# A change to a kernel

A Trainium2 kernel in raw Bass. Each change is traced through the code before it is run; then its result is given, and at the end why.

## The inputs

The reference program's inputs, by name, type and shape:

~~~text
x: float32 [128, 32, 512]
cond_128: float32 [128, 128]
fside_S_0: float32 [32]
L0_cond_W0: float32 [128, 128]
L0_cond_b0: float32 [128]
L0_cond_W1: float32 [128, 128]
L0_cond_b1: float32 [128]
L0_cond_W2: float32 [128, 8]
L0_cond_b2: float32 [8]
L0_cond_weight: float32 [8, 32, 32, 1]
L0_cond_bias_k: float32 [8, 32]
L0_ffn_A: float32 [4, 16, 512]
L0_ffn_B: float32 [4, 512, 16]
L0_ffn_Wr: float32 [4, 512]
L1_cond_weight: float32 [32, 8, 9]
L1_cond_c_weight: float32 [32, 128]
L1_ffn_weight: float32 [512, 512]
L1_ffn_lora_A: float32 [8, 512, 16]
L1_ffn_lora_B: float32 [8, 16, 512]
L1_ffn_gw1: float32 [32, 512]
L1_ffn_gb1: float32 [32]
L1_ffn_ln_gamma: float32 [32]
L1_ffn_ln_beta: float32 [32]
L1_ffn_gw2: float32 [8, 32]
L1_ffn_gb2: float32 [8]
~~~

## The kernel

This version passes the check below. Parts that the changes do not touch are left out, as marked.

~~~python
import concourse.bass as bass
from concourse import mybir
from contextlib import ExitStack
def adaln_ffn_kernel(nc: bass.Bass, x, cond, fside, w0, b0, w1, b1, w2, b2, mixw, mixb, ffa, ffb, ffr,
                     convw, ctxw, wmain, lora_a, lora_b, gw1, gb1, gamma, beta, gw2, gb2, out):
    fp32 = mybir.dt.float32
    fp32r = mybir.dt.float32r
    ALU = mybir.AluOpType
    ACT = mybir.ActivationFunctionType
    AXX = mybir.AxisListType.X
    P = 128
    NB, C, H = x.shape
    K0 = mixw.shape[0]
    E0, R0 = ffa.shape[0], ffa.shape[1]
    ER0 = E0 * R0
    UC = ER0 + E0
    SCALE0 = 16.0 / float(R0) ** 0.5
    E1, R1 = lora_a.shape[0], lora_a.shape[2]
# ... lines 19 to 24 stand in the diff
    ALPHA = 1.0 / R1
    EPS = 1e-05
    BT = P // C
    NT = 4
    NS = NB // (BT * NT)
    Q = 4
    M = H // Q
    HC = H // P
    SH = 3
    ST = NT * H
# ... lines 35 to 37 left out
    with ctx:
        def sb(name, shape, dt=fp32):
            return ctx.enter_context(nc.sbuf_tensor(name, shape, dt))
        def sem(name):
            return ctx.enter_context(nc.semaphore(name))
        def row(v, axis, n):
            v = v.unsqueeze(axis)
            shape = list(v.shape)
            shape[axis] = n
            return v.broadcast_to(shape)
        def wait(eng, s, value):
            if not isinstance(value, int) or value > 0:
                eng.wait_ge(s, value)
        y_all = sb("y_all", [P, NS * ST])
# ... lines 52 to 59 stand in the diff
        o1 = [sb(f"o1_{i}", [P, Q, BT, C]) for i in range(2)]
        o1h = [sb(f"o1h{i}", [P, Q, P], fp32r) for i in range(2)]
        o1l = [sb(f"o1l{i}", [P, Q, P], fp32r) for i in range(2)]
# ... lines 63 to 67 left out
        b_hi = sb("b_hi", [P, H], fp32r)
        b_lo = sb("b_lo", [P, H], fp32r)
        ga = sb("ga", [P, Q, GC])
        cw = sb("cw", [P, SH, Q, C])
        lb_hi = sb("lb_hi", [P, H], fp32r)
        lb_lo = sb("lb_lo", [P, H], fp32r)
        gw2bd = sb("gw2bd", [P, NT, E1])
# ... lines 75 to 82 left out
        hs = sb("hs", [P, NT, G1])
        ha = sb("ha", [P, NT, G1])
        hb = sb("hb", [P, NT, G1])
        hr = sb("hr", [P, NT, G1])
        hT = sb("hT", [P, P])
        gb1_b = sb("gb1_b", [P, G1])
        gamma_b = sb("gamma_b", [P, G1])
        beta_b = sb("beta_b", [P, G1])
        gb2_b = sb("gb2_b", [P, E1])
        repmask = sb("repmask", [P, BT])
        upper = sb("upper", [P, E1, E1])
        sel0 = sb("sel0", [P, E0])
        sel1 = sb("sel1", [P, 2, E1])
        mhalf = sb("mhalf", [P, NT])
        small = sb("small", [P, 24, NT])
        sc0 = sb("sc0", [P, 8, NT, E0])
        pair0 = sb("pair0", [P, 2, NT, E0, E0])
# ... lines 100 to 106 stand in the diff
        at = [2 * ST]
        def early(parts, shape):
            n = 1
            for d in shape:
                n *= d
            a = y_all[0:parts, at[0]:at[0] + n]
            at[0] += n
            assert at[0] <= NS * ST
            if len(shape) == 1:
                return a
            names = "abcd"[:len(shape)]
            return a.rearrange(f"p ({' '.join(names)}) -> p {' '.join(names)}",
                               **{k: d for k, d in zip(names[1:], shape[1:])})
        wn = early(P, [HC, H])
# ... lines 121 to 154 left out
        ps_t = pb("ps_t")
        ps_v = pb("ps_v")
        ps_d = [pb("ps_d0"), pb("ps_d1")]
        ps_c = pb("ps_c")
        ps_g = pb("ps_g")
# ... lines 160 to 163 left out
        s_ld = {n: sem(f"ld_{n}") for n in ("cond", "w0", "w1", "w2", "b0", "b1", "b2", "side", "aw", "mixw", "mixb", "bn", "w", "gate", "ctx", "conv",
                                            "lora", "lora_a", "rows")}
# ... lines 166 to 169 left out
        names = ("condT", "pm", "h1", "ctxT", "b", "h2", "gw1", "att", "ctx", "rs", "attT", "mix0", "mix1")
        s_sp = {n: sem(f"setup_ps_{n}") for n in names}
        s_ss = {n: sem(f"setup_sb_{n}") for n in names}
        s_wps, s_whi, s_wlo = sem("w_ps"), sem("w_hi"), sem("w_lo")
        s_mps, s_msa, s_msd = sem("mix_ps"), sem("mix_copied_act"), sem("mix_copied_dve")
# ... lines 175 to 180 stand in the diff
        s_up, s_u = sem("u_ps"), sem("u_copied")
        s_bd, s_vb = sem("mixbd_ready"), sem("vbias_ready")
        s_vp, s_v = sem("v_ps"), sem("v_ready")
        s_df0, s_ex0 = sem("gate0_shifted"), sem("gate0_exp")
        s_c0 = sem("gate0_chain")
        s_gm, s_gtp, s_gt = sem("gm_ready"), sem("gmT_ps"), sem("gmT_copied")
        s_dp, s_x1 = sem("delta_ps"), sem("x1_ready")
        s_xpd, s_xpa, s_xph = sem("xp_dve"), sem("xp_act"), sem("xp_first_half")
# ... lines 189 to 195 stand in the diff
        s_rp, s_r = sem("router_ps"), sem("router_read")
        s_df1, s_ex1 = sem("gate1_shifted"), sem("gate1_exp")
# ... lines 198 to 202 left out
        s_lp, s_yo = sem("lora_ps"), [sem(f"out_ready{i}") for i in range(NT)]
        s_out = [[sem(f"out_stored{i}_{t}") for t in range(NT)] for i in range(2)]
# ... lines 205 to 212 stand in the diff
        ps_w = [ps_a[0], ps_a[1], ps_d[0], ps_d[1]]
        MG = C // 4
        GWC = NT * UC
        ps_m = [ps_c, ps_g, ps_d[0], ps_d[1]]
        def chain(eng, s, base):
            n = [0]
            def link(ins, now=True):
                n[0] += 1
                ins.then_inc(s, 1)
                if now:
                    eng.wait_ge(s, base + n[0])
            return link, n
        def shifted(i, u, into, first=0, tiles=NT):
            b, q = i // Q, i % Q
            return (into[C * q:C * q + C, b, first:first + tiles, 1:M + 1],
                    y_all[C * b:C * b + C, bass.ds(u * ST + first * H, tiles * H)]
# ... lines 229 to 234 stand in the diff
            with eng.Fori(1, NS // 2 - 1) as k:
                step(k * 2, 0, k)
# ... lines 237 to 239 left out
        def has(s, ahead):
            return not isinstance(s, int) or 0 <= s + ahead < NS
        def at_step(s, n):
            return isinstance(s, int) and s == n
        def upto(count, most):
            return min(count, most) if isinstance(count, int) else count
        block = ctx.enter_context(nc.Block())
        @block.sync
        def _(sp):
# ... lines 249 to 255 left out
            sp.dma_start(mbn, row(mixb, 1, BT)).then_inc(s_ld["mixb"], 16)
# ... lines 257 to 263 left out
            sp.dma_start(gw1n, gw1).then_inc(s_ld["gate"], 16)
            sp.dma_start(gw2n, row(gw2, 1, NT)).then_inc(s_ld["gate"], 16)
# ... lines 266 to 268 left out
            for e in range(E1):
                sp.dma_start(ga[:, :, G1 + e * R1:G1 + (e + 1) * R1],
                             lora_a[e].rearrange("(m q) r -> m q r", q=Q)).then_inc(s_ld["lora_a"], 16)
            wait(sp, s_cbias, 16)
            sp.dma_start(bias[0][:, :, :, :].rearrange("p t b c -> p (t b c)"),
                         cbias[0:NT * P].partition_broadcast(P)).then_inc(s_bias[0], 16)
            def step(s, par, k):
                if has(s, 0) and has(s, 2):
                    wait(sp, s_x1, s * NT + NT)
                    sp.dma_start(xs[par][:, :, :],
                                 x_v[bass.ds(s + 2, 1)].rearrange("s p t h -> p (s t) h")).then_inc(s_x[par], 16)
                if has(s, 0) and has(s, 1):
                    wait(sp, s_o1, s * NT)
# ... lines 282 to 295 left out
        def _(pool):
# ... lines 297 to 300 left out
            pool.memset(upper[:, :, :], 1.0).then_inc(s_id, 1)
# ... lines 302 to 313 left out
            pool.affine_select(out=upper[:, :, :], in_=upper[:, :, :], compare_op=ALU.is_gt, fill=0.0, base=0,
                               pattern=[[-1, E1], [1, E1]], channel_multiplier=0).then_inc(s_const, 1)
# ... lines 316 to 330 left out
            pool.memset(gw2bd[:, :, :], 0.0).then_inc(s_zero, 1)
            def mixing(u):
                wait(pool, s_vp, u)
                pool.tensor_tensor(
                    mixbd[:, :, :, :],
                    mix_all[:, :, bass.ds(u * (NT * BT), NT * BT)].rearrange("p o (t r) -> p t r o", r=BT),
                    row(row(repmask[:, :], 1, NT), 3, C), ALU.mult).then_inc(s_bd, 1)
                if isinstance(u, int) and u == 0:
                    pool.wait_ge(s_ss["rs"], 1)
                wait(pool, s_v, u)
                pool.tensor_tensor(vb[:, :, :], row(mixbias[:, bass.ds(u * NT, NT)], 2, UC),
                                   row(rs[:, :], 1, NT), ALU.mult).then_inc(s_vb, 1)
            def rstd(u):
                pool.wait_ge(s_var, u + 1)
                pool.tensor_tensor(small[:, 16, :], small[:, 15, :], mhalf[:, :], ALU.pow).then_inc(s_rstd, 1)
            pool.wait_ge(s_ld["bn"], 16 * E0)
            pool.tensor_copy(bn2, row(bn, 2, 2)).then_inc(s_bn, 1)
            for d, src in ((gb1_b, gb1), (gamma_b, gamma), (beta_b, beta), (gb2_b, gb2)):
# ... lines 349 to 351 left out
            pool.wait_ge(s_msd, MG // 2)
            pool.wait_ge(s_mbsb, 1)
# ... lines 354 to 369 stand in the diff
                wait(pool, s_ltp, u - 1)
                pool.tensor_tensor(
                    ltw[buffer].rearrange("p (t e r) -> p t e r", t=NT, e=E1),
                    tmp_all[:, bass.ds(u * (NT * ER1), NT * ER1)].rearrange("p (t e r) -> p t e r", t=NT, e=E1),
                    row(wst_all[:, bass.ds(u * NT, NT), 0, :], 3, R1), ALU.mult).then_inc(s_lt, 1)
            def split(s, par, k):
                if has(s, 2):
                    weigh(s + 2, par)
                if has(s, 0) and has(s, 1):
                    pool.wait_ge(s_lth, s + 2)
                    wait(pool, s_lp, s * NT)
                    pool.tensor_tensor(lt_lo[1 - par][:, :], lt[1 - par][:, :], lt_hi[1 - par][:, :].bitcast(fp32),
                                       ALU.subtract).then_inc(s_ltl, 1)
            steps(pool, split, -1, NS - 1)
        @block.scalar
        def _(act):
            act.dma_start(b0c, b0.rearrange("(p a) -> p a", a=1)).then_inc(s_ld["b0"], 16)
            act.dma_start(b1c, b1.rearrange("(p a) -> p a", a=1)).then_inc(s_ld["b1"], 16)
            def x_transposed(u, tiles=range(NT)):
                for t in tiles:
                    act.wait_ge(s_xtp, u * NT + t + 1)
                    if t == 0:
                        wait(act, s_up, u)
                    nc.scalar.activation(xT[:, t, :, :].rearrange("p c m -> p (c m)"), ps_a[t % 2][:, :],
                                         ACT.Copy).then_inc(s_xt, 1)
            def u_out(u):
                act.wait_ge(s_up, u + 1)
                wait(act, s_vp, u)
                nc.scalar.activation(u_sb[:, :, :].rearrange("p t c -> p (t c)"), ps_a[0][:, 0:NT * UC],
                                     ACT.Copy).then_inc(s_u, 1)
# ... lines 400 to 404 left out
            nc.scalar.activation(h1, ps_t[:, 0:P], ACT.Gelu, bias=b0c).then_inc(s_ss["h1"], 1)
            act.wait_ge(s_sp["h2"], 1)
            act.wait_ge(s_ld["b1"], 16)
            nc.scalar.activation(h2, ps_t[:, 0:P], ACT.Gelu, bias=b1c).then_inc(s_ss["h2"], 1)
            act.wait_ge(s_attd, 1)
            nc.scalar.activation(atte, att, ACT.Exp).then_inc(s_atte, 1)
            x_transposed(0, (0, 1))
            act.wait_ge(s_sp["mix0"], 1)
            nc.scalar.activation(mixn[:, 0:C // 2, :, :],
                                 row(ps_d[0][:, :].rearrange("p (o i) -> p o i", i=C), 2, BT), ACT.Copy)\
              .then_inc(s_ss["mix0"], 1)
            for g in range(0, MG, 2):
                act.wait_ge(s_mps, g + 1)
                nc.scalar.activation(mix_all[:, 4 * g:4 * g + 4, :].rearrange("p o b -> p (o b)"),
                                     ps_m[g % 4][:, :], ACT.Copy).then_inc(s_msa, 1)
                if g == 2:
                    x_transposed(0, (2, 3))
            u_out(0)
            x_transposed(1, (0, 1))
            gate0_exp(0)
            x_transposed(1, (2, 3))
            act.wait_ge(s_ss["ctx"], 1)
# ... lines 427 to 433 stand in the diff
                def o_hi(t):
                    act.wait_ge(s_o1, s * NT + t + 1)
                    wait(act, s_mp, s * NT + max(t - 1, 0))
# ... lines 437 to 447 stand in the diff
                        to, source = shifted(i, s + 1, xp[1 - par], first, tiles)
                        last = nc.scalar.activation(to, source, ACT.Copy)
                    return last
                def gm_out():
                    act.wait_ge(s_gtp, s + 2)
                    wait(act, s_dp, (s + 1) * NT)
                    nc.scalar.activation(gmT[:, :], ps_t[:, :], ACT.Copy).then_inc(s_gt, 1)
                def gate1_exp():
                    act.wait_ge(s_df1, s)
                    nc.scalar.activation(sc1[:, 2, :, :], sc1[:, 1, :, :], ACT.Exp).then_inc(s_ex1, 1)
                if at_step(s, -1):
                    gm_out()
                    u_out(1)
                    act.wait_ge(s_x1, 2)
# ... lines 462 to 467 stand in the diff
                if at_step(s, 0):
                    w_hi(2)
# ... lines 470 to 476 stand in the diff
                else:
                    if has(s, 1):
# ... lines 479 to 491 stand in the diff
                    act.wait_ge(s_x1, (s + 1) * NT + NT)
                    wait(act, s_cp, s * NT)
                    copies(3, 8)
                if has(s, 0):
# ... lines 496 to 503 stand in the diff
                    u_out(s + 2)
                if at_step(s, NS - 1):
                    ga_out(2)
                    o_hi(2)
                    ga_out(3)
                    o_hi(3)
                    return
                if has(s, 0):
                    o_hi(2)
# ... lines 513 to 523 stand in the diff
                if has(s, 1):
                    act.wait_ge(s_ltp, s + 2)
                    wait(act, s_lp, s * NT)
                    wait(act, s_ltl, s - 1)
                    last = nc.scalar.activation(lt_hi[1 - par][:, :], ps_a[1 - par][:, :], ACT.Copy)
                    if has(s, 0):
                        last = nc.scalar.activation(lt[1 - par][:, :], ps_a[1 - par][:, :], ACT.Copy)
# ... lines 531 to 533 left out
        def _(dve):
            link, n = chain(dve, s_sd, 0)
            V = nc.vector
            qm = "p (m q) -> p q m"
            mq = "p (q m) -> p q m"
            def gates0(u):
# ... lines 540 to 542 left out
                V.tensor_tensor(v[:, :, :], ps_v[:, 0:NT * UC].rearrange("p (t c) -> p t c", t=NT), vb[:, :, :],
                                ALU.add).then_inc(s_v, 1)
                dve.wait_ge(s_v, u + 1)
                lg = v[:, :, ER0:UC]
                link(V.reduce_max(small[:, 0, :], lg, AXX))
                V.tensor_tensor(sc0[:, 0, :, :], lg, row(small[:, 0, :], 2, E0), ALU.subtract).then_inc(s_df0, 1)
# ... lines 549 to 563 left out
                wait(dve, s_gtp, u)
                link(V.tensor_copy(gms[:, :, 0, :].bitcast(fp32r), gm[:, :, :]))
                V.tensor_tensor(gms[:, :, 1, :], gm[:, :, :], gms[:, :, 0, :], ALU.subtract).then_inc(s_gm, 1)
# ... lines 567 to 570 left out
            V.tensor_copy(condT, ps_c[:, 0:P]).then_inc(s_ss["condT"], 1)
# ... lines 572 to 575 left out
            V.tensor_scalar(att, att, sm[:, 0:1], None, ALU.subtract).then_inc(s_attd, 1)
# ... lines 577 to 579 left out
            V.tensor_scalar(att, atte, sm[:, 2:3], None, ALU.mult).then_inc(s_ss["att"], 1)
            dve.wait_ge(s_sp["attT"], 1)
            V.tensor_copy(attT, ps_v[0:K0, 0:P]).then_inc(s_ss["attT"], 1)
# ... lines 583 to 593 left out
            V.tensor_copy(pm[:, :, :].rearrange("p c u -> p (c u)"), ps_c[:, 0:HC * UC]).then_inc(s_ss["pm"], 1)
            dve.wait_ge(s_sp["mix1"], 1)
            V.tensor_copy(mixn[:, C // 2:C, :, :], row(ps_d[1][:, :].rearrange("p (o i) -> p o i", i=C), 2, BT))\
             .then_inc(s_ss["mix1"], 1)
# ... lines 598 to 606 left out
            dve.wait_ge(s_sp["gw1"], 1)
# ... lines 608 to 610 left out
            V.tensor_copy(ga[:, :, 0:G1], ps_v[:, GWC:GWC + Q * G1].rearrange("p (q g) -> p q g", q=Q))\
             .then_inc(s_ss["gw1"], 1)
            dve.wait_ge(s_sp["b"], 1)
            link(V.tensor_copy(b_hi[:, :].rearrange(mq, q=Q), ps_t[:, :].rearrange(qm, q=Q)))
            V.tensor_tensor(b_lo[:, :].rearrange(mq, q=Q), ps_t[:, :].rearrange(qm, q=Q),
                            b_hi[:, :].bitcast(fp32).rearrange(mq, q=Q), ALU.subtract).then_inc(s_ss["b"], 1)
            dve.wait_ge(s_ld["lora"], 16)
            link(V.tensor_copy(lb_hi[:, :].rearrange(mq, q=Q), lbn.rearrange(qm, q=Q)))
            V.tensor_tensor(lb_lo[:, :].rearrange(mq, q=Q), lbn.rearrange(qm, q=Q),
                            lb_hi[:, :].bitcast(fp32).rearrange(mq, q=Q), ALU.subtract).then_inc(s_lb, 1)
            dve.wait_ge(s_sp["rs"], 1)
            V.tensor_copy(rs[:, :], ps_c[:, 0:UC]).then_inc(s_ss["rs"], 1)
            dve.wait_ge(s_sp["ctxT"], 1)
            V.tensor_copy(ctxT, ps_g[:, 0:C]).then_inc(s_ss["ctxT"], 1)
            gates0(0)
            dve.wait_ge(s_sp["ctx"], 1)
            dve.wait_ge(s_ld["side"], 16)
# ... lines 628 to 653 stand in the diff
                    chosen.then_inc(s_cnt, 1)
                    dve.wait_ge(s_cnt, 1)
                else:
                    link(chosen)
                    link(V.reduce_sum(cnt1[:, :, :], oh[:, :, :, :].rearrange("p t c e -> p c e t"), AXX), False)
                dve.wait_ge(s_ex1, u + 1)
                link(V.tensor_tensor(exs1[:, :, :, :], row(sc1[:, 2], 2, 2), oh[:, :, :, :], ALU.mult))
                if not at_step(u, NS - 1):
                    link(V.tensor_tensor(cnt[:, :, :], cnt[:, :, :], cnt1[:, :, :], ALU.add), False)
                exf = exs1[:, :, :, :].rearrange("p t c e -> p t (c e)")
                link(V.reduce_sum(small[:, 5, :], exf, AXX))
                link(V.reciprocal(small[:, 6, :], small[:, 5, :]))
                link(V.scalar_tensor_tensor(
# ... lines 667 to 676 stand in the diff
                    V.tensor_tensor(o1[t % 2][:, :, :, :].rearrange("m p b o -> m b p o"),
                                    ps_c[:, :].rearrange("m (b p o) -> m b p o", b=BT, p=Q),
                                    row(bias[par][:, t, :, :], 2, Q), ALU.add).then_inc(s_o1, 1)
                def x1_out(t):
                    dve.wait_ge(s_dp, (s + 1) * NT + t + 1)
                    V.tensor_tensor(y_all[:, bass.ds((s + 1) * ST + t * H, H)].rearrange("p (q m) -> p q m", q=Q),
                                    ps_d[t % 2][:, :].rearrange("p (q m) -> p q m", q=Q),
                                    xs[1 - par][:, t, :].rearrange("p (m q) -> p q m", q=Q), ALU.add)\
                     .then_inc(s_x1, 1)
                def copies(n, base, first=0, tiles=NT):
                    for i in range(base, base + n):
                        to, source = shifted(i, s + 1, xp[1 - par], first, tiles)
                        last = V.tensor_scalar(to, source, 1.0, None, ALU.mult)
                    return last
                if at_step(s, -1):
# ... lines 692 to 695 left out
                    x1_out(2)
                    x1_out(3)
# ... lines 698 to 712 stand in the diff
                if has(s, 1):
                    for t in range(NT):
                        x1_out(t)
                    if at_step(s, 0):
                        for i in range(EARLY_DVE):
                            to, source = shifted(i, 0, xp[0], NT // 2, NT // 2)
                            last = V.tensor_scalar(to, source, 1.0, None, ALU.mult)
                        last.then_inc(s_xpd, 1)
                    dve.wait_ge(s_x1, (s + 1) * NT + NT)
                    wait(dve, s_cp, s * NT)
                    copies(2, 0)
                if has(s, 0) and has(s, 1) and not at_step(s, 0):
# ... lines 725 to 727 left out
                if has(s, 0) and has(s, 1):
                    y_out(s, 0)
# ... lines 730 to 733 left out
                if has(s, 1):
                    copies(3, 5).then_inc(s_xpd, 1)
                    y_out(s, 1)
                if has(s, 2):
                    gates0(s + 2)
# ... lines 739 to 763 stand in the diff
            link(V.tensor_scalar(allowed[:, :, :], ps_g[:, 0:2 * E1].rearrange("p (c e) -> p c e", c=2),
                                 float(CAPACITY), None, ALU.is_le))
            def allow(first, last):
                part = wst_all[:, first * NT:last * NT]
                link(V.tensor_tensor(part, part, row(allowed[:, :, :], 1, (last - first) * NT), ALU.mult))
                return V.tensor_tensor(part[:, :, 0, :], part[:, :, 0, :], part[:, :, 1, :], ALU.add)
            link(allow(0, 1))
            V.tensor_tensor(ltw[0].rearrange("p (t e r) -> p t e r", t=NT, e=E1),
                            tmp_all[:, 0:NT * ER1].rearrange("p (t e r) -> p t e r", t=NT, e=E1),
                            row(wst_all[:, 0:NT, 0, :], 3, R1), ALU.mult).then_inc(s_lt, 1)
            allow(1, 2).then_inc(s_w, 1)
            allow(2, NS).then_inc(s_w, 1)
            y_out(NS - 1, 2)
            y_out(NS - 1, 3)
            dve.wait_ge(s_lth, 1)
            V.tensor_tensor(lt_lo[0][:, :], ps_a[0][:, :], lt_hi[0][:, :].bitcast(fp32), ALU.subtract)\
             .then_inc(s_ltf, 1)
            dve.wait_ge(s_y, NS * NT)
            def finish(s, par, k):
                if has(s, 0):
                    for t in range(NT):
                        dve.wait_ge(s_lp, s * NT + t + 1)
                        wait(dve, s_out[par][t], k * 16)
                        V.tensor_tensor(yo[par][t].rearrange(qm, q=Q), ps_l[t][:, :].rearrange(mq, q=Q),
                                        y_all[:, bass.ds(s * ST + t * H, H)].rearrange(mq, q=Q),
                                        ALU.add).then_inc(s_yo[t], 1)
            steps(dve, finish, 0, NS - 1)
        @block.tensor
        def _(pe):
            T = nc.tensor
            idp = ident[:, :]
# ... lines 795 to 809 left out
            def mix(u):
                pe.wait_ge(s_u, u + 1)
                pe.wait_ge(s_bd, u + 1)
                wait(pe, s_v, u)
                wait(pe, s_r, u - 2)
                for t in range(NT):
                    last = T.matmul(ps_v[:, t * UC:(t + 1) * UC],
# ... lines 817 to 819 left out
            def main(u, t, phases=range(Q)):
                if phases[0] == 0:
                    pe.wait_ge(s_o1l, u * NT + t + 1)
                    if t < 2 and has(u, 1):
# ... lines 824 to 833 stand in the diff
            pe.wait_ge(s_ld["cond"], 16)
            T.transpose(ps_c[:, 0:P], condn, idp).then_inc(s_sp["condT"], 1)
            pe.wait_ge(s_ld["w0"], 16)
            pe.wait_ge(s_ss["condT"], 1)
            T.matmul(ps_t[:, 0:P], w0n, condT, start=True, stop=True).then_inc(s_sp["h1"], 1)
            pe.wait_ge(s_ld["w1"], 16)
            pe.wait_ge(s_ss["h1"], 1)
            T.matmul(ps_t[:, 0:P], w1n, h1, start=True, stop=True).then_inc(s_sp["h2"], 1)
            pe.wait_ge(s_ld["w2"], 16)
            pe.wait_ge(s_ss["h2"], 1)
            T.matmul(ps_t[:, 0:K0], h2, w2n, start=True, stop=True).then_inc(s_sp["att"], 1)
# ... lines 845 to 847 left out
            pe.wait_ge(s_ss["att"], 1)
            T.transpose(ps_v[0:K0, 0:P], att, idp).then_inc(s_sp["attT"], 1)
# ... lines 850 to 853 left out
            pe.wait_ge(s_ss["attT"], 1)
# ... lines 855 to 865 left out
            for g in range(MG):
                if g < 4:
                    pe.wait_ge(s_ss[("pm", "condT", "mix0", "mix1")[g]], 1)
# ... lines 869 to 872 left out
                pe.wait_ge(s_ss["mix0" if g < MG // 2 else "mix1"], 1)
# ... lines 874 to 887 left out
            T.transpose(ps_v[:, GWC + Q * G1:GWC + Q * G1 + E1], gw2n.rearrange("e t c -> e (t c)"),
                        ident[0:E1, 0:E1]).then_inc(s_sp["gw1"], 1)
# ... lines 890 to 896 left out
            T.transpose(ps_g[:, 0:C], ctxn, ident[0:C, 0:C]).then_inc(s_sp["ctxT"], 1)
            pe.wait_ge(s_ss["gw1"], 1)
            mix(0)
            pe.wait_ge(s_ss["ctxT"], 1)
            T.matmul(ps_g[:, 0:C], condT, ctxT, start=True, stop=True).then_inc(s_sp["ctx"], 1)
# ... lines 902 to 908 left out
            def step(s, par, k):
                def conv(t):
                    if t == 0 and at_step(s, 0):
                        pe.wait_ge(s_xph, 2)
                    elif t == (2 if at_step(s, 0) else 0):
                        pe.wait_ge(s_xpd, s + 1)
                        pe.wait_ge(s_xpa, s + 1)
                    wait(pe, s_o1, s * NT + t)
                    for b in range(BT):
                        for j in range(SH):
                            last = T.matmul(ps_c[:, b * P:(b + 1) * P], xp[par][:, b, t, j:j + M],
                                            cw[:, j, :, :].rearrange("p q o -> p (q o)"),
                                            start=(j == 0), stop=(j == SH - 1))
                    last.then_inc(s_cp, 1)
# ... lines 923 to 928 stand in the diff
                    last.then_inc(s_gp, 1)
                def delta(t):
                    if t < 2:
                        wait(pe, s_y, s * NT)
                        wait(pe, s_x1, s * NT + NT)
# ... lines 934 to 936 left out
                    T.matmul(ps_d[t % 2][:, :], lhs, b_hi[:, :], start=True, stop=False)
                    T.matmul(ps_d[t % 2][:, :], lhs, b_lo[:, :], start=False, stop=True).then_inc(s_dp, 1)
                def x_transposed(t):
                    if t == 0:
                        pe.wait_ge(s_x[par], 16 * (k + 2))
                        pe.wait_ge(s_u, s + 2)
                    wait(pe, s_xt, (s + 2) * NT + max(t - 1, 0))
                    t1(s + 2, xs[par], t)
                ahead = has(s, 0) and has(s, 2)
                def w_transposed(q):
# ... lines 947 to 953 left out
                    for c in range(HC):
                        last = T.transpose(ps_w[q][:, c * P:(c + 1) * P],
                                           wn[:, c, :].rearrange("p (m q) -> p q m", q=Q)[:, q, :], idp)
                    last.then_inc(s_wps, 1)
                def gm_transposed():
                    pe.wait_ge(s_gm, s + 2)
                    wait(pe, s_ht, s - 1)
                    for t in range(NT):
                        last = T.transpose(ps_t[:, t * P:(t + 1) * P],
                                           gms[:, t, :, :].rearrange("p a c -> p (a c)"), idp)
                    last.then_inc(s_gtp, 1)
                if at_step(s, 0):
                    pe.wait_ge(s_cw, 1)
                    pe.wait_ge(s_zero, 4)
# ... lines 968 to 975 stand in the diff
                    gm_transposed()
                    x_transposed(1)
                    x_transposed(2)
                    pe.wait_ge(s_gt, 2)
                    pe.wait_ge(s_wlo, Q)
                    delta(0)
                    delta(1)
                    x_transposed(3)
                    delta(2)
                    delta(3)
# ... lines 986 to 1003 stand in the diff
                        pe.wait_ge(s_gt, s + 2)
                        delta(0)
# ... lines 1006 to 1018 stand in the diff
                        delta(2)
                    if ahead:
                        x_transposed(2)
                    if has(s, 1):
# ... lines 1023 to 1030 stand in the diff
                    main(s, 0, (0, 1))
                    gates(1)
                    conv(2)
                    main(s, 0, (2,))
                    gates(2)
                    conv(3)
                    main(s, 0, (3,))
                    gates(3)
                    main(s, 1)
                    main(s, 2, (0, 1, 2))
# ... lines 1041 to 1047 stand in the diff
                    conv(2)
                    main(s, 1)
                if has(s, 2):
                    mix(s + 2)
                if at_step(s, -1):
# ... lines 1053 to 1063 stand in the diff
            pe.wait_ge(s_cnt, 1)
            for t in range(NT):
                last = T.matmul(ps_g[:, 0:2 * E1], ones[:, :], oh[:, t, :, :].rearrange("p c e -> p (c e)"),
                                start=False, stop=(t == NT - 1))
            last.then_inc(s_cntp, 1)
            main(NS - 1, 3, (2, 3))
            pe.wait_ge(s_lb, 1)
            def lora(s, par, k):
                def weighted_transposed():
                    pe.wait_ge(s_lt, s + 2)
                    wait(pe, s_lth, s)
                    for t in range(NT):
                        last = T.transpose(ps_a[1 - par][:, t * P:(t + 1) * P],
                                           ltw[1 - par][:, t * P:(t + 1) * P], idp)
                    last.then_inc(s_ltp, 1)
                def high(t):
                    wait(pe, s_yo[t], s)
# ... lines 1081 to 1086 left out
                if at_step(s, 0):
# ... lines 1088 to 1094 left out
                    pe.wait_ge(s_y, NS * NT)
# ... lines 1096 to 1111 left out
def kernel(**inputs):
# ... lines 1113 to 1122 left out
    shape = _np.shape(inputs['x'])
# ... lines 1124 to 1127 left out
~~~

## The check

Each version is built for the chip and then run in the instruction-level simulator with its race detector on. The run must end, and the outputs must be finite and agree with the reference within bounds. A version can fail by a data race, a semaphore race, a deadlock, NaN or inf, wrong values, a read of memory that it has not written, or a refusal by the build. The simulator fills memory that was never written with NaN and refuses most reads of bytes that still belong to an earlier tile.

## Change 1, to the kernel above

~~~diff
--- before.py
+++ after.py
@@ -19,6 +19,7 @@
     ER1 = E1 * R1
     G1 = gw1.shape[0]
     GC = G1 + ER1
+    MC = (x.shape[2] + GC) // 2
     TAPS = convw.shape[2]
     CG = convw.shape[1]
     CAPACITY = int(3.0 * NB * C / E1)
@@ -52,8 +53,8 @@
         tmp_all = sb("tmp_all", [P, NS * NT * ER1])
         wst_all = sb("wst_all", [P, NS * NT, 2, E1])
         mix_all = sb("mix_all", [P, C, NB])
-        wt_hi = sb("wt_hi", [P, Q, H], fp32r)
-        wt_lo = sb("wt_lo", [P, Q, H], fp32r)
+        wt_hi = sb("wt_hi", [P, Q, H + GC], fp32r)
+        wt_lo = sb("wt_lo", [P, Q, H + GC], fp32r)
         xs = [sb(f"xs{i}", [P, NT, H]) for i in range(2)]
         xT = sb("xT", [P, NT, HC, P])
         xp = [sb(f"xp{i}", [P, BT, NT, M + 2]) for i in range(2)]
@@ -100,7 +101,7 @@
         sc1 = sb("sc1", [P, 6, NT, E1])
         oh = sb("oh", [P, NT, 2, E1])
         exs1 = sb("exs1", [P, NT, 2, E1])
-        pair1 = sb("pair1", [P, 2, NT, E1, E1])
+        pair1 = sb("pair1", [P, NT, E1, E1])
         cnt = sb("cnt", [P, 2, E1])
         cnt1 = sb("cnt1", [P, 2, E1])
         allowed = sb("allowed", [P, 2, E1])
@@ -175,6 +176,7 @@
         s_mbps, s_mbsb = sem("mixbias_ps"), sem("mixbias_sb")
         s_cw, s_bn = sem("convw_ready"), sem("b_doubled")
         s_lb = sem("lora_b_split")
+        s_gah, s_gal = sem("ga_hi"), sem("ga_lo")
         s_sc, s_sd = sem("setup_chain_act"), sem("setup_chain_dve")
         s_attd, s_atte = sem("att_shifted"), sem("att_exp")
         s_xtp, s_xt = sem("xT_ps"), sem("xT_copied")
@@ -189,7 +191,7 @@
         s_cp, s_o1 = sem("conv_ps"), sem("o1_ready")
         s_o1h, s_o1l = sem("o1_hi"), sem("o1_lo")
         s_gp, s_g = sem("ga_ps"), sem("ga_copied")
-        s_mp, s_y = sem("main_ps"), sem("y_ready")
+        s_ma, s_mp, s_y = sem("main_first_half_ps"), sem("main_ps"), sem("y_ready")
         s_c1 = sem("norm_chain")
         s_var, s_rstd = sem("var_ready"), sem("rstd_ready")
         s_h, s_htp, s_ht = sem("hidden_ready"), sem("hT_ps"), sem("hT_copied")
@@ -205,8 +207,8 @@
         s_ltf = sem("first_weightedT_lo")
         ltw = [xs[0][:, i, :] for i in range(2)]
         lt = [xs[1][:, i, :] for i in range(2)]
-        lt_hi = [wt_hi[:, i, :] for i in range(2)]
-        lt_lo = [wt_lo[:, i, :] for i in range(2)]
+        lt_hi = [wt_hi[:, i, 0:H] for i in range(2)]
+        lt_lo = [wt_lo[:, i, 0:H] for i in range(2)]
         yo = [[xT[:, t, :, :].rearrange("p c m -> p (c m)") for t in range(NT)],
               [xp[0][:, :, :, :].rearrange("p b t m -> p (b t m)")[:, t * H:(t + 1) * H] for t in range(NT)]]
         ps_l = [ps_c, ps_g, ps_d[0], ps_d[1]]
@@ -229,6 +231,7 @@
                     .rearrange("p (t q m) -> p t q m", t=tiles, q=Q)[:, :, q, :])
         EARLY_DVE = 10
         N_C0, N_C1, N_C2 = 13, 8, 13
+        N_C1A = 6
         def steps(eng, step, first, last):
             for s in range(first, 2):
                 step(s, s % 2, s // 2)
@@ -354,16 +357,20 @@
             mixing(0)
             mixing(1)
             def step(s, par, k):
+                if has(s, -1):
+                    rstd(s - 1)
                 if has(s, 2):
                     mixing(s + 2)
+                if at_step(s, 0):
+                    pool.wait_ge(s_gah, 1)
+                    pool.tensor_tensor(wt_lo[:, :, H:H + GC], ga[:, :, :], wt_hi[:, :, H:H + GC].bitcast(fp32),
+                                       ALU.subtract).then_inc(s_gal, 1)
                 for t in range(NT):
                     if at_step(s, NS - 1) and t == NT - 1:
                         rstd(s)
                     pool.wait_ge(s_o1h, s * NT + t + 1)
                     pool.tensor_tensor(o1l[t % 2][:, :, :], o1[t % 2][:, :, :, :].rearrange("p q b c -> p q (b c)"),
                                        o1h[t % 2][:, :, :].bitcast(fp32), ALU.subtract).then_inc(s_o1l, 1)
-                if not at_step(s, NS - 1):
-                    rstd(s)
             steps(pool, step, 0, NS - 1)
             def weigh(u, buffer):
                 pool.wait_ge(s_w, 1 if at_step(u, 1) else 2)
@@ -427,7 +434,7 @@
             act.dma_start(cbias.rearrange("(b c) -> b c", c=C), ctxb).then_inc(s_cbias, 16)
             def w_hi(q):
                 act.wait_ge(s_wps, q + 1)
-                nc.scalar.activation(wt_hi[:, q, :].rearrange("p (q m) -> p q m", q=Q),
+                nc.scalar.activation(wt_hi[:, q, 0:H].rearrange("p (q m) -> p q m", q=Q),
                                      ps_w[q][:, :].rearrange("p (m q) -> p q m", q=Q),
                                      ACT.Copy).then_inc(s_whi, 1)
             def step(s, par, k):
@@ -437,11 +444,16 @@
                     nc.scalar.activation(o1h[t % 2][:, :, :], o1[t % 2][:, :, :, :].rearrange("p q b c -> p q (b c)"),
                                          ACT.Copy).then_inc(s_o1h, 1)
                 def ga_out(t):
-                    act.wait_ge(s_gp, s * NT + t + 1)
+                    if at_step(s, NS - 1):
+                        act.wait_ge(s_gp, t + 1)
+                        at = 0
+                    else:
+                        act.wait_ge(s_y, s * NT + t + 1)
+                        at = H - MC
                     if t == 0:
                         wait(act, s_h, s)
-                    nc.scalar.activation(hs[:, t, :], ps_g[:, 0:G1], ACT.Copy)
-                    nc.scalar.activation(tmp_all[:, bass.ds((s * NT + t) * ER1, ER1)], ps_g[:, G1:GC],
+                    nc.scalar.activation(hs[:, t, :], ps_g[:, at:at + G1], ACT.Copy)
+                    nc.scalar.activation(tmp_all[:, bass.ds((s * NT + t) * ER1, ER1)], ps_g[:, at + G1:at + GC],
                                          ACT.Copy).then_inc(s_g, 1)
                 def copies(n, base, first=0, tiles=NT):
                     for i in range(base, base + n):
@@ -462,6 +474,9 @@
                     copies(BT * Q - EARLY_DVE, EARLY_DVE, 0, NT // 2).then_inc(s_xph, 1)
                     w_hi(0)
                     w_hi(1)
+                    act.wait_ge(s_ss["gw1"], 1)
+                    act.wait_ge(s_ld["lora_a"], 16 * E1)
+                    nc.scalar.activation(wt_hi[:, :, H:H + GC], ga[:, :, :], ACT.Copy).then_inc(s_gah, 1)
                     act.wait_ge(s_x1, NT)
                     copies(BT * Q - EARLY_DVE, EARLY_DVE, NT // 2, NT // 2).then_inc(s_xpa, 1)
                     return
@@ -470,7 +485,6 @@
                     w_hi(3)
                     o_hi(0)
                     gate0_exp(1)
-                    ga_out(0)
                     x_transposed(2, (0,))
                     gm_out()
                     x_transposed(2, (1, 2, 3))
@@ -479,13 +493,14 @@
                         gm_out()
                     if has(s, 0):
                         o_hi(0)
+                    if at_step(s, NS - 1):
                         ga_out(0)
+                    if has(s, 2):
+                        x_transposed(s + 2)
                     if has(s, -1):
                         act.wait_ge(s_htp, s)
                         wait(act, s_rp, s - 1)
                         nc.scalar.activation(hT[:, :], ps_t[:, 0:P], ACT.Copy).then_inc(s_ht, 1)
-                    if has(s, 2):
-                        x_transposed(s + 2)
                 if has(s, -1) and not has(s, 1):
                     gate1_exp()
                 if has(s, 1):
@@ -496,8 +511,10 @@
                     o_hi(1)
                 if has(s, 1):
                     copies(3, 11)
-                if has(s, 0):
+                if at_step(s, NS - 1):
                     ga_out(1)
+                elif has(s, 0):
+                    ga_out(0)
                 if has(s, -1) and has(s, 1):
                     gate1_exp()
                 if has(s, 2):
@@ -513,11 +530,12 @@
                 if has(s, 1):
                     copies(2, 14).then_inc(s_xpa, 1)
                 if has(s, 0):
-                    ga_out(2)
+                    ga_out(1)
                 if has(s, 2):
                     gate0_exp(s + 2)
                 if has(s, 0):
                     o_hi(3)
+                    ga_out(2)
                     ga_out(3)
             steps(act, step, -1, NS)
             def split(s, par, k):
@@ -628,26 +646,34 @@
             V.tensor_tensor(ctxb, ps_g[:, 0:C], fsb, ALU.add).then_inc(s_ss["ctx"], 1)
             dve.wait_ge(s_ld["rows"], 16 * 4)
             def y_out(u, t):
-                dve.wait_ge(s_mp, u * NT + t + 1)
-                yt = y_all[:, bass.ds(u * ST + t * H, H)]
-                V.tensor_tensor(yt, ps_d[t % 2][:, :], yt, ALU.add).then_inc(s_y, 1)
+                if at_step(u, NS - 1):
+                    dve.wait_ge(s_mp, u * NT + t + 1)
+                    yt = y_all[:, bass.ds(u * ST + t * H, H)]
+                    V.tensor_tensor(yt, ps_d[t % 2][:, :], yt, ALU.add).then_inc(s_y, 1)
+                else:
+                    dve.wait_ge(s_ma, u * NT + t + 1)
+                    yt = y_all[:, bass.ds(u * ST + t * H, MC)]
+                    V.tensor_tensor(yt, ps_d[t % 2][:, 0:MC], yt, ALU.add)
+                    dve.wait_ge(s_mp, u * NT + t + 1)
+                    yt = y_all[:, bass.ds(u * ST + t * H + MC, H - MC)]
+                    V.tensor_tensor(yt, ps_g[:, 0:H - MC], yt, ALU.add).then_inc(s_y, 1)
             def w_lo(q):
                 dve.wait_ge(s_whi, q + 1)
-                V.tensor_tensor(wt_lo[:, q, :].rearrange(mq, q=Q), ps_w[q][:, :].rearrange(qm, q=Q),
-                                wt_hi[:, q, :].bitcast(fp32).rearrange(mq, q=Q), ALU.subtract).then_inc(s_wlo, 1)
+                V.tensor_tensor(wt_lo[:, q, 0:H].rearrange(mq, q=Q), ps_w[q][:, :].rearrange(qm, q=Q),
+                                wt_hi[:, q, 0:H].bitcast(fp32).rearrange(mq, q=Q), ALU.subtract).then_inc(s_wlo, 1)
             def choices(u):
                 link, n = chain(dve, s_c2, u * N_C2)
                 dve.wait_ge(s_rp, u + 1)
                 V.tensor_tensor(sc1[:, 0], ps_v[:, 0:NT * E1].rearrange("p (t e) -> p t e", t=NT),
                                 row(gb2_b[:, :], 1, NT), ALU.add).then_inc(s_r, 1)
                 dve.wait_ge(s_r, u + 1)
-                link(V.tensor_tensor(pair1[:, 0], row(sc1[:, 0], 2, E1), row(sc1[:, 0], 3, E1), ALU.is_gt), False)
+                link(V.tensor_tensor(pair1[:, :, :, :], row(sc1[:, 0], 2, E1), row(sc1[:, 0], 3, E1), ALU.is_gt), False)
                 link(V.reduce_max(small[:, 4, :], sc1[:, 0], AXX))
-                link(V.tensor_tensor(pair1[:, 1], pair1[:, 0], row(upper[:, :, :], 1, NT), ALU.mult), False)
+                link(V.tensor_tensor(pair1[:, :, :, :], pair1[:, :, :, :], row(upper[:, :, :], 1, NT), ALU.mult), False)
                 V.tensor_tensor(sc1[:, 1], sc1[:, 0], row(small[:, 4, :], 2, E1), ALU.subtract).then_inc(s_df1, 1)
                 dve.wait_ge(s_c2, u * N_C2 + n[0])
-                link(V.reduce_sum(sc1[:, 3], pair1[:, 1], AXX), False)
-                link(V.reduce_sum(sc1[:, 4], pair1[:, 1].rearrange("p t e j -> p t j e"), AXX))
+                link(V.reduce_sum(sc1[:, 3], pair1[:, :, :, :], AXX), False)
+                link(V.reduce_sum(sc1[:, 4], pair1[:, :, :, :].rearrange("p t e j -> p t j e"), AXX))
                 link(V.tensor_tensor(sc1[:, 5], sc1[:, 3], sc1[:, 4], ALU.subtract))
                 chosen = V.tensor_tensor(oh[:, :, :, :], row(sc1[:, 5], 2, 2), row(sel1[:, :, :], 1, NT), ALU.is_equal)
                 if at_step(u, NS - 1):
@@ -667,10 +693,33 @@
                     out=wst_all[:, bass.ds(u * NT, NT), :, :].rearrange("p t c e -> p t (c e)"), in0=exf,
                     scalar=ALPHA, in1=row(small[:, 6, :], 2, 2 * E1), op0=ALU.mult, op1=ALU.mult))
                 assert at_step(u, NS - 1) or n[0] == N_C2, n[0]
+            def norm_first(u):
+                link, n = chain(dve, s_c1, u * N_C1)
+                dve.wait_ge(s_g, u * NT + NT)
+                link(V.tensor_tensor(ha[:, :, :], hs[:, :, :], row(gb1_b[:, :], 1, NT), ALU.add))
+                link(V.reduce_sum(small[:, 12, :], ha[:, :, :], AXX))
+                link(V.scalar_tensor_tensor(out=hb[:, :, :], in0=row(small[:, 12, :], 2, G1), scalar=-1.0 / G1,
+                                            in1=ha[:, :, :], op0=ALU.mult, op1=ALU.add))
+                link(V.tensor_tensor(ha[:, :, :], hb[:, :, :], hb[:, :, :], ALU.mult))
+                link(V.reduce_sum(small[:, 14, :], ha[:, :, :], AXX))
+                V.tensor_scalar(small[:, 15, :], small[:, 14, :], 1.0 / G1, EPS, ALU.mult, ALU.add)\
+                 .then_inc(s_var, 1)
+                link(V.tensor_tensor(ha[:, :, :], hb[:, :, :], row(gamma_b[:, :], 1, NT), ALU.mult), False)
+                assert n[0] == N_C1A, n[0]
+            def norm_last(u):
+                link, n = chain(dve, s_c1, u * N_C1 + N_C1A)
+                dve.wait_ge(s_c1, u * N_C1 + N_C1A)
+                dve.wait_ge(s_rstd, u + 1)
+                link(V.tensor_tensor(hb[:, :, :], ha[:, :, :], row(small[:, 16, :], 2, G1), ALU.mult))
+                link(V.tensor_tensor(ha[:, :, :], hb[:, :, :], row(beta_b[:, :], 1, NT), ALU.add))
+                wait(dve, s_htp, u)
+                V.tensor_scalar(hr[:, :, :], ha[:, :, :], 0.0, None, ALU.max).then_inc(s_h, 1)
+                assert n[0] == N_C1 - N_C1A, n[0]
             def step(s, par, k):
                 def o_out(t):
                     dve.wait_ge(s_cp, s * NT + t + 1)
-                    wait(dve, s_gp, s * NT + max(t - 1, 0))
+                    if at_step(s, NS - 1):
+                        wait(dve, s_gp, t - 1)
                     wait(dve, s_o1l, s * NT + max(t - 1, 0))
                     if t == 0:
                         dve.wait_ge(s_bias[par], 16 * (k + 1))
@@ -698,15 +747,18 @@
                     w_lo(0)
                     w_lo(1)
                     return
+                if has(s, -1) and has(s, 0):
+                    norm_first(s - 1)
                 if has(s, 0):
                     o_out(0)
+                if has(s, -1) and has(s, 0):
+                    norm_last(s - 1)
                 if at_step(s, 0):
                     gates0(1)
                     w_lo(2)
                     w_lo(3)
                     o_out(1)
                 if at_step(s, NS - 1):
-                    y_out(s - 1, 3)
                     o_out(1)
                 if has(s, -1) and not has(s, 1):
                     choices(s - 1)
@@ -739,25 +791,12 @@
                 if has(s, 0):
                     o_out(3)
                     y_out(s, 2 if has(s, 1) else 0)
-                    link, n = chain(dve, s_c1, s * N_C1)
-                    dve.wait_ge(s_g, s * NT + NT)
-                    link(V.tensor_tensor(ha[:, :, :], hs[:, :, :], row(gb1_b[:, :], 1, NT), ALU.add))
-                    link(V.reduce_sum(small[:, 12, :], ha[:, :, :], AXX))
-                    link(V.scalar_tensor_tensor(out=hb[:, :, :], in0=row(small[:, 12, :], 2, G1), scalar=-1.0 / G1,
-                                                in1=ha[:, :, :], op0=ALU.mult, op1=ALU.add))
-                    link(V.tensor_tensor(ha[:, :, :], hb[:, :, :], hb[:, :, :], ALU.mult))
-                    link(V.reduce_sum(small[:, 14, :], ha[:, :, :], AXX))
-                    V.tensor_scalar(small[:, 15, :], small[:, 14, :], 1.0 / G1, EPS, ALU.mult, ALU.add)\
-                     .then_inc(s_var, 1)
-                    link(V.tensor_tensor(ha[:, :, :], hb[:, :, :], row(gamma_b[:, :], 1, NT), ALU.mult))
-                    if not at_step(s, NS - 2):
-                        y_out(s, 3 if has(s, 1) else 1)
-                    dve.wait_ge(s_rstd, s + 1)
-                    link(V.tensor_tensor(hb[:, :, :], ha[:, :, :], row(small[:, 16, :], 2, G1), ALU.mult))
-                    link(V.tensor_tensor(ha[:, :, :], hb[:, :, :], row(beta_b[:, :], 1, NT), ALU.add))
-                    wait(dve, s_htp, s)
-                    V.tensor_scalar(hr[:, :, :], ha[:, :, :], 0.0, None, ALU.max).then_inc(s_h, 1)
-                    assert n[0] == N_C1, n[0]
+                    if has(s, 1):
+                        y_out(s, 3)
+                    else:
+                        norm_first(s)
+                        y_out(s, 1)
+                        norm_last(s)
             steps(dve, step, -1, NS)
             link, n = chain(dve, s_c3, 0)
             dve.wait_ge(s_cntp, 1)
@@ -824,10 +863,21 @@
                         pe.wait_ge(s_x1, (u + 1) * NT + 3 + t)
                     else:
                         wait(pe, s_y, u * NT + t - 1)
-                for q in phases:
-                    for n, (a, w) in enumerate(((o1h, wt_hi), (o1h, wt_lo), (o1l, wt_hi))):
-                        last = T.matmul(ps_d[t % 2][:, :], a[t % 2][:, q, :], w[:, q, :],
-                                        start=(q == 0 and n == 0), stop=(q == Q - 1 and n == 2))
+                def product(bank, first, columns):
+                    for q in phases:
+                        for n, (a, w) in enumerate(((o1h, wt_hi), (o1h, wt_lo), (o1l, wt_hi))):
+                            last = T.matmul(bank[:, 0:columns], a[t % 2][:, q, :], w[:, q, first:first + columns],
+                                            start=(q == 0 and n == 0), stop=(q == Q - 1 and n == 2))
+                    return last
+                if at_step(u, NS - 1):
+                    last = product(ps_d[t % 2], 0, H)
+                else:
+                    if at_step(u, 0) and t == 0:
+                        pe.wait_ge(s_gal, 1)
+                    product(ps_d[t % 2], 0, MC).then_inc(s_ma, 1)
+                    wait(pe, s_y, u * NT + t)
+                    wait(pe, s_g, u * NT + t)
+                    last = product(ps_g, MC, MC)
                 if phases[-1] == Q - 1:
                     last.then_inc(s_mp, 1)
             pe.wait_ge(s_const, 1)
@@ -923,6 +973,7 @@
                 def gates(t):
                     pe.wait_ge(s_o1, s * NT + t + 1)
                     wait(pe, s_g, s * NT + t)
+                    wait(pe, s_y, s * NT)
                     for q in range(Q):
                         last = T.matmul(ps_g[:, 0:GC], o1[t % 2][:, q, :, :].rearrange("p b c -> p (b c)"),
                                         ga[:, q, :], start=(q == 0), stop=(q == Q - 1))
@@ -968,8 +1019,6 @@
                     conv(0)
                     w_transposed(2)
                     w_transposed(3)
-                    pe.wait_ge(s_ld["lora_a"], 16 * E1)
-                    gates(0)
                     conv(1)
                     pe.wait_ge(s_wlo, 2)
                     x_transposed(0)
@@ -986,18 +1035,12 @@
                 else:
                     if has(s, 0):
                         conv(0)
-                    if at_step(s, NS - 1):
-                        main(s - 1, 3, (2, 3))
                     if has(s, 1):
                         gm_transposed()
                     if ahead:
                         x_transposed(0)
-                    if has(s, 0):
+                    if at_step(s, NS - 1):
                         gates(0)
-                    if has(s, -1):
-                        pe.wait_ge(s_h, s)
-                        pe.wait_ge(s_gt, upto(s + 2, NS))
-                        T.transpose(ps_t[:, 0:P], hr[:, :, :].rearrange("p t g -> p (t g)"), idp).then_inc(s_htp, 1)
                     if at_step(s, -1):
                         u_products(1, (2,))
                     if has(s, 1):
@@ -1006,13 +1049,6 @@
                         delta(1)
                     if at_step(s, -1):
                         u_products(1, (3,))
-                    if at_step(s, NS):
-                        main(NS - 1, 2, (3,))
-                    if has(s, -1):
-                        pe.wait_ge(s_ht, s)
-                        pe.wait_ge(s_v, upto(s + 2, NS))
-                        T.matmul(ps_v[:, 0:NT * E1], hT[:, :], gw2bd[:, :, :].rearrange("p t e -> p (t e)"),
-                                 start=True, stop=True).then_inc(s_rp, 1)
                     if ahead:
                         x_transposed(1)
                     if has(s, 1):
@@ -1023,8 +1059,19 @@
                         delta(3)
                     if ahead:
                         x_transposed(3)
+                    if has(s, -1):
+                        pe.wait_ge(s_h, s)
+                        pe.wait_ge(s_gt, upto(s + 2, NS))
+                        T.transpose(ps_t[:, 0:P], hr[:, :, :].rearrange("p t g -> p (t g)"), idp).then_inc(s_htp, 1)
                     if has(s, 0):
                         conv(1)
+                    if at_step(s, NS):
+                        main(NS - 1, 2, (3,))
+                    if has(s, -1):
+                        pe.wait_ge(s_ht, s)
+                        pe.wait_ge(s_v, upto(s + 2, NS))
+                        T.matmul(ps_v[:, 0:NT * E1], hT[:, :], gw2bd[:, :, :].rearrange("p t e -> p (t e)"),
+                                 start=True, stop=True).then_inc(s_rp, 1)
                 if at_step(s, NS):
                     main(NS - 1, 3, (0, 1))
                 if at_step(s, NS - 1):
@@ -1041,7 +1088,6 @@
                     return
                 if has(s, 0):
                     main(s, 0)
-                    gates(1)
                 if ahead:
                     u_products(s + 2)
                 if has(s, 0):
@@ -1053,11 +1099,9 @@
                     w_transposed(0)
                     w_transposed(1)
                 if has(s, 0):
-                    gates(2)
                     conv(3)
                     main(s, 2)
-                    gates(3)
-                    main(s, 3, (0, 1) if at_step(s, NS - 2) else range(Q))
+                    main(s, 3)
             steps(pe, step, -1, NS)
             pe.wait_ge(s_c2, (NS - 1) * N_C2)
             T.matmul(ps_g[:, 0:2 * E1], ones[:, :], cnt[:, :, :].rearrange("p c e -> p (c e)"), start=True, stop=False)
~~~

### Trace

1. Inventory, in the diff's order.
- `MC = (x.shape[2] + GC) // 2` is new. `wt_hi` and `wt_lo` widen to `H + GC`, and `pair1` loses its leading 2.
- New semaphores are `s_gah`, `s_gal` and `s_ma`. `lt_hi`/`lt_lo` are cut to `0:H`, and `N_C1A = 6`.
- Pool: `rstd(s - 1)` moves to the step start, and a low part of `ga` goes into `wt_lo`.
- ACT: `w_hi` is sliced, `ga` is copied into `wt_hi`, `ga_out` reads `ps_g` at an offset, and its calls are reordered.
- DVE: `y_out` has two halves, `pair1` is updated in place, and the norm is split into `norm_first` and `norm_last`, one step later. `o_out` drops most `s_gp` waits.
- PE: `main` becomes two products in `ps_d` and `ps_g`. `gates` remains only for NS-1, and the router transpose and matmul move later.

2. Shapes. `hT` is 128 wide for NT*G1, so G1=32. `ltw` views H as NT*ER1. With H=512, ER1=128 and GC=160, so MC=336 and H-MC=176. `product(ps_g, MC, MC)` covers weight columns 336..671, exactly H+GC. In `ps_g`, columns 0..175 are the y tail and 176..335 are the gate columns. `at = H - MC` = 176 and `at + GC` = 336 match. Each output is 336 fp32, inside a 512-column bank. The widening costs 5120 B per partition, less the saving in `pair1`; the total cannot be formed because allocations are left out.

3. Who writes the new weight columns? ACT at step -1 waits `s_ss["gw1"]` and `s_ld["lora_a"]` at 16*E1, the full count, then writes `wt_hi[:, :, H:H + GC]` with `s_gah`. Pool at step 0 waits it, writes `wt_lo[:, :, H:H + GC]` and increments `s_gal`. PE waits `s_gal` before the first product at u=0. `w_lo` and `w_hi` touch only `0:H`. The removed PE wait on `lora_a` is covered for the last-step `gates` by gal, gah and lora_a. Closed.

4. `ps_g` ownership for u=2. Before t=0 PE waits `s_y` 8 and `s_g` 8; before t=1 it waits 9 and 9. So both readers of the previous tile are finished. `y_out` reads `ps_g` after `s_mp`, and `ga_out` reads it only after `s_y` u*NT+t+1. DVE and ACT therefore never read the bank together, the collision the Trainium skill's PSUM page warns about even for two reads. At u=0 the `ps_g` reader `ctxb` precedes the `x1_out` that PE waits on. The products are consecutive groups in different banks, each with its own start flag.

5. `ps_d` reuse. For t=2, PE waits `s_y` u*NT+1, so both halves of y(0) are done. For t=0 it waits `s_x1` (u+1)*NT+3, after `x1_out(2)` read `ps_d[0]`. At NS-1, t=0 waits (NS-1)*NT-1, which is `y_out(NS-2, 2)`. That and `y_out(NS-2, 3)` now run in step NS-2, so removing the later call is balanced. `y_out`'s first half has no increment, but DVE is FIFO and the second half's increment follows it; the two output ranges are disjoint.

6. Could `o_out` overwrite `o1` too early without `s_gp`? In normal steps its readers are `o_hi` and the Pool subtraction, and `s_o1l` s*NT+t-1 covers tile t-2 for both. At NS-1 `gates` also reads it: `wait(dve, s_gp, t - 1)` gives 1 for t=2 and 2 for t=3, as the restarted `s_gp` count requires. `ga_out` there waits t+1. Closed.

7. Chain counts. `norm_first` links ha, sum, hb, square, sum, gamma: 6. `norm_last` links 2, total 8 = `N_C1`. The gamma link does not wait itself, but `dve.wait_ge(s_c1, u * N_C1 + N_C1A)` does before `ha` is read. `hs` is overwritten only after `wait(act, s_h, s)`, hence after norm(s-1). In `choices`, the first `pair1` write is unwaited, but the `reduce_max` link waits for a count covering both. The multiply is elementwise onto the same addresses, and the later wait precedes both sums. The count stays 13.

8. Deadlock in a middle step s=2. DVE `norm_first(1)` needs `s_g` 8. ACT gives it at the end of step 1, after `y_out(1, 3)`, already issued by DVE. Pool's leading `rstd(1)` needs only that `s_var`. DVE then does `o_out(0)` and `norm_last(1)`, which waits `s_htp` 1, met in step 1. PE runs `conv(0)`, gm, x and delta, then waits `s_h` 2. ACT order gm, `o_hi(0)`, x, hT matches PE's x before the hidden transpose. `gm_transposed` waits `s_ht` 1 before reusing `ps_t`, and the hidden transpose waits `s_gt` 4.

9. Is there a cycle through `gate1_exp`? ACT now runs `ga_out(0)`, needing `s_y` 9, before `gate1_exp`. `choices` on DVE waits `s_ex1`. If the middle-step call to `choices(s - 1)` stands before `y_out(s, 0)`, DVE and ACT wait on each other. That call lies in the left-out lines 725-727 or 730-733. The missing `copies` for indices 2..4, `o_out(1)`, `o_out(2)` and `choices` fit the gaps in either arrangement. The deciding line is left out, so this remains a risk, not a finding.

10. The rest of step 2: `main(2, 0)` needs no `ga_out` of step 2. DVE `y_out(2, 0)` releases `ga_out(0)`, which releases the `ps_g` product of `main(2, 1)`. `o_hi(1)` precedes `ga_out(0)`, so `s_o1l` is available. `o_hi(2)` needs `s_mp` 9 and `conv(2)`, both ahead of `main(2, 1)`. `ga_out(1)` precedes `o_hi(3)`. It needs `y_out(2, 1)`, which follows `main(2, 1)`, while `main(2, 3)` is later. No cycle here.

11. Last steps. At NS-1 Pool does `rstd(NS-2)` first and `rstd(NS-1)` before the low part for t=3. DVE's `norm_first` needs `ga_out(3)`, preceded by `o_hi(2)` needing `s_mp` of `main(s, 0)`. PE issues `main(s, 0, (3,))` before `gates(3)`. `y_out(s, 1)` needs `main(s, 1)`, which follows. PE at NS waits `s_h` NS, then finishes tiles 2 and 3. The final counting write to `ps_g` follows the last `ga_out` through `s_h`.

12. Values. Before NS-1, gate and lora products are now hi*hi + hi*lo + lo*hi, the form already used for y; only lo*lo and rounding of the low parts are lost. A near-tie in routing could flip, though that is unlikely.

13. Weighing: no certain fault. The riskiest access is ACT's read of `ps_g` beside DVE and PE, closed by `act.wait_ge(s_y, s * NT + t + 1)` and `wait(pe, s_g, u * NT + t)`. Residual doubts are the hidden place of `choices`, SBUF space and rounding. The forecast is a pass.

Verdict before the run: it passes the check (chance of passing: 80 in 100).

### Result

The version passed the check.

## Why change 1 passed

A near version failed with a data race:

~~~text
PsumBankConflict: PSUM bank conflict (core 0): Activation READ(ps_g) and the earlier DVE READ(ps_g) both use PSUM bank 7, partitions 0-31, and nothing orders them: the earlier instruction is DVE instruction #120 and engine Activation is only synchronized with DVE instructions through #103.
Prior Instruction I-1366 : DVE TensorTensor wait:S[main_ps]>=1 out=[dt.float32@y_all_set+336:[[16384, 128], [1, 176]]] in=[dt.float32@ps_g_set:[[512, 128], [1, 176]], dt.float32@y_all_set+336:[[16384, 128], [1, 176]]] op=AluOpType.add  update:S[y_ready]++1
[cut]
~~~

From that version to this one:

~~~diff
--- before.py
+++ after.py
@@ -449,5 +449,5 @@
                         at = 0
                     else:
-                        act.wait_ge(s_mp, s * NT + t + 1)
+                        act.wait_ge(s_y, s * NT + t + 1)
                         at = H - MC
                     if t == 0:
~~~

It could most easily have broken in `ps_g`. `last = product(ps_g, MC, MC)` leaves the y tail in columns 0 to 175 and the gate columns in 176 to 335 of one PSUM bank. DVE reads the first part, `ps_g[:, 0:H - MC]`, and ACT reads the second, from `at = H - MC`.

The near version held ACT only by `act.wait_ge(s_mp, s * NT + t + 1)`. DVE waits for the same semaphore value before its tail read, so one matmul completion released both. The message names that pair: DVE I-1366, waiting `main_ps>=1` and reading 176 columns, against an Activation read of `ps_g` in bank 7, with ACT synchronized only through DVE #103 and not #120. The columns are disjoint, but the message's rule is bank and partitions. The Trainium skill's PSUM page says the same: two engines' reads of one bank and quadrant collide.

Here `act.wait_ge(s_y, s * NT + t + 1)` waits for the increment carried by that DVE tail read itself, so ACT reads after DVE has finished. Before the next tile's `ps_g` product, PE holds `wait(pe, s_y, u * NT + t)` and `wait(pe, s_g, u * NT + t)`, so neither reader is overwritten. At NS-1 the gates use `s_gp`, and `y_out` does not read `ps_g`.

On a chip. No chip run of this version is shown, and a pass in the simulator leaves that open.

The trace in hindsight. The forecast was right, and step 4 decided it: it put `ga_out` behind `s_y` and named the read-against-read collision that the near run shows. The message's offset 336 and count 176 confirm step 2's MC and H-MC.

Step 9 rested on left-out lines. The pass settles it: had `choices(s - 1)` stood before `y_out(s, 0)`, DVE would wait for `s_ex1`, and ACT, inside `ga_out(0)`, for `s_y`, for ever. Step 2's open space total and step 12's guess on rounding are settled too, for this check and its inputs only.

To carry over. When a matmul output is widened so that two engines read different columns of one PSUM bank, check that the second reader waits on the first reader's completion and not on the matmul semaphore that both share; then check that the added wait closes no cycle.
